# A change to a kernel

A Trainium2 kernel in raw Bass. Each change is traced through the code before it is run; then its result is given, and at the end why.

## The inputs

From the reference program:

~~~python
kernel_name = 'mk_gps_d1_gnn_r8_e12f5e'
~~~

The reference program's inputs, by name, type and shape:

~~~text
x: float32 [1250, 512]
src: int32 [41250]
dst: int32 [41250]
L0_gnn_W_self: float32 [512, 512]
L0_gnn_W_neigh: float32 [512, 512]
L0_gnn_b: float32 [512]
L0_mix_W_qkv: float32 [1536, 512]
L0_mix_b_qkv: float32 [1536]
L0_mix_W_out: float32 [512, 512]
L0_mix_b_out: float32 [512]
L0_ffn_router_w1: float32 [128, 512]
L0_ffn_router_b1: float32 [128]
L0_ffn_router_w2: float32 [8, 128]
L0_ffn_router_b2: float32 [8]
L0_ffn_norm_s_w: float32 [512]
L0_ffn_norm_s_b: float32 [512]
L0_ffn_norm_t_w: float32 [512]
L0_ffn_norm_t_b: float32 [512]
L0_ffn_sp_in_w: float32 [4, 1536, 512]
L0_ffn_sp_in_b: float32 [4, 1536]
L0_ffn_sp_out_w: float32 [4, 512, 512]
L0_ffn_sp_out_b: float32 [4, 512]
L0_ffn_tq_w: float32 [4, 512, 512]
L0_ffn_tq_b: float32 [4, 512]
L0_ffn_tk_w: float32 [4, 512, 512]
L0_ffn_tk_b: float32 [4, 512]
L0_ffn_tv_w: float32 [4, 512, 512]
L0_ffn_tv_b: float32 [4, 512]
L0_ffn_tp_w: float32 [4, 512, 512]
L0_ffn_tp_b: float32 [4, 512]
L0_ffn_cross_in_w: float32 [1536, 512]
L0_ffn_cross_in_b: float32 [1536]
L0_ffn_cross_out_w: float32 [512, 512]
L0_ffn_cross_out_b: float32 [512]
L0_ffn_norm_mlp_w: float32 [512]
L0_ffn_norm_mlp_b: float32 [512]
L0_ffn_mlp_w1: float32 [2048, 512]
L0_ffn_mlp_b1: float32 [2048]
L0_ffn_mlp_w2: float32 [512, 2048]
L0_ffn_mlp_b2: float32 [512]
~~~

## The kernel

This version passes the check below. Parts that the changes do not touch are left out, as marked.

~~~python
import numpy as np
from contextlib import ExitStack
import concourse.bass as bass
from concourse import mybir
F32 = mybir.dt.float32
F32R = mybir.dt.float32r
F16 = mybir.dt.float16
BF16 = mybir.dt.bfloat16
I32 = mybir.dt.int32
ACT = mybir.ActivationFunctionType
ALU = mybir.AluOpType
AX = mybir.AxisListType
NODES, D, HEADS, EXPERTS = 1250, 512, 8, 4
HD = D // HEADS
SCALE = HD ** -0.5
TOK = 125
NT = NODES // TOK
FB = D // 128
NP = 418
TP = 3 * NP
EDGES = 2 * 20000 + NODES
ET = 125
CH = 3
NCH = EDGES // (ET * CH)
EPC = ET * CH
WIN = 32
NW = 40
DH = NT * WIN
WSHIFT = 512
MAGIC = 12582912.0
NEG = -3.0e38
EPS = 1e-5
MLPQ = 4
BLK = FB * 128
V_GNN, V_MIX, V_MIXO = 0, 4, 16
V_SW, V_SB, V_TW, V_TB = 20, 24, 28, 32
V_CIN, V_COUT, V_MW, V_MB, V_M1, V_M2, V_R1 = 36, 48, 52, 56, 60, 76, 80
NVEC = 81
def slots_of(lengths):
    out = []
    for n in lengths:
        out += [r % 3 for r in range(n)]
    return out
STRETCH = [8] + [3] * 4 + [4] + ([3] * 4 + [4]) * 3 + [8] * 4
SLOTS = slots_of(STRETCH)
def since(k):
    for d in range(1, k + 1):
        if SLOTS[k - d] == SLOTS[k]:
            return d
    return None
def since_in_loop(base, length, passes, r):
    return min(since(base + length * i + r) for i in range(passes))
W_GNN, W_MIX, W_MIXO = 0, 8, 20
W_SP, W_TP, W_CR, W_MLP = 24, 40, 56, 72
assert len(SLOTS) == W_MLP + 32
PROBS, PT = 6, 3
ROUTE_STEPS = 10
EDGE_KEYS, EDGE_INSIDE, EDGE_BOUNDS, EDGE_DONE = 9, 21, 25, 28
AGG_OF, AGG_BANK = [0, 2, 3, 4], [0, 0, 3, 0]
RING = 5
def score_plan(causal):
    plan, at = [], 0
    for n in range(2 * NT):
        g = (n % NT) // 2
        width = 2 * TOK * (g + 1) if causal else NODES
        count = -(-width // 512)
        banks = [(at + j) % RING for j in range(count)]
        if count == 3:
            odd = 2 if banks[2] == 0 else 0
            sizes = [418 if j == odd else 416 for j in range(3)]
        elif count == 2:
            sizes = [width // 2 // 2 * 2, width - width // 2 // 2 * 2]
        else:
            sizes = [width]
        first = [sum(sizes[:j]) for j in range(count)]
        pieces = list(zip(banks, first, sizes))
        plan.append((width, pieces))
        at = (at + count) % RING
    return plan
def runs_of(pieces):
    runs = []
    for bank, first, n in pieces:
        if runs and runs[-1][0] + runs[-1][1] == bank and runs[-1][3] == n:
            runs[-1][1] += 1
        else:
            runs.append([bank, 1, first, n])
    return runs
def build(nc, A, out):
    ctx = ExitStack()
    with ctx:
        def sem(name):
            return ctx.enter_context(nc.semaphore(name))
        place = {"end": -(-nc.sbuf_base // 64) * 64}
        def sb(name, shape, dt, pos=None):
            pos = place["end"] if pos is None else pos
            size = 2 if dt in (F16, BF16) else 4
            for s in shape[1:]:
                size *= s
            place["end"] = pos + -(-size // 64) * 64
            assert place["end"] <= nc.sbuf_usable_end, name
            return nc.alloc_sbuf_tensor_at(name, shape, dt, offset=pos)
        ident = sb("ident", [128, 128], F32)
# ... lines 103 to 182 left out
        v_tok = sb("v_tok", [TOK, NT, 2, 128], F32R)
        probs = sb("probs", [TOK, PROBS, NODES], F32)
        pt_hi = sb("pt_hi", [TOK, PT, 4 * TOK], F32R)
        pt_lo = sb("pt_lo", [TOK, PT, 4 * TOK], F32R)
        o_half = sb("o_half", [128, 2 * TOK], F32)
        stats = sb("stats", [TOK, PROBS, 8], F32)
        ps = ctx.enter_context(nc.psum_tensor("ps", [128, 8, 512], F32))
        d_x1 = nc.dram_tensor("d_x1", [TOK, NT, D], F32, kind="Internal").ap()
        d_xn = nc.dram_tensor("d_xn", [TOK, NT, D], F32, kind="Internal").ap()
        d_xt = nc.dram_tensor("d_xt", [2, 128, FB, TP], F32, kind="Internal").ap()
# ... lines 193 to 259 left out
        s_recip = sem("s_recip")
        s_prob = sem("s_prob")
        s_pt = sem("s_pt")
        s_pt_hi = sem("s_pt_hi")
        s_pt_lo = sem("s_pt_lo")
        s_pv = sem("s_pv")
        s_o_half = sem("s_o_half")
        s_o = sem("s_o")
        s_xc_hi = sem("s_xc_hi")
        s_xc_lo = sem("s_xc_lo")
# ... lines 270 to 281 left out
        TR1 = 12
        TR2 = TR1 + NT
        TR3 = TR2 + 12
        TR4 = TR3 + NT
        TR5 = TR4 + 12
        TR6 = TR5 + NT
        GAP = {0: 0, TR2: NT, TR4: 2 * NT}
        TRD = {0: 0, TR2: 12, TR4: 24}
        TB = [(0, 4), (4, 4), (8, 2)]
        ATT = [
            ("sp", W_SP, False), ("tp", W_TP, True), ("cr", W_CR, False)]
        NBATCH = [2 * sum(g + 1 if c else 5 for g in range(5)) for _, _, c in ATT]
        PLAN = [score_plan(c) for _, _, c in ATT]
        def before(a, n, of):
            return sum(of(PLAN[a][x][1]) for x in range(n))
        def so_far(a, i, n, of):
            return 4 * sum(before(x, 2 * NT, of) for x in range(a)) + before(a, 2 * NT, of) * i + before(a, n, of)
        runs_in = lambda pieces: len(runs_of(pieces))
        shifts_in = lambda pieces: int(len(runs_of(pieces)) > 1)
        BASE_B = [sum(4 * n for n in NBATCH[:a]) for a in range(3)]
        def batches(a):
            return [(g, b) for g in range(NT) for b in range(g % 5 + 1 if ATT[a][2] else 5)]
        def order(a, g):
            nb = g % 5 + 1 if ATT[a][2] else 5
            steps = [("t", b) for b in range(min(2, nb))]
            late = [n for n in (2 * g + 4, 2 * g + 5) if n < 2 * NT]
            for b in range(nb):
                if b in (0, 2) and late:
                    steps.append(("s", late.pop(0)))
                steps.append(("p", b))
                if b + 2 < nb:
                    steps.append(("t", b + 2))
            steps += [("s", n) for n in late]
            return steps
        block = ctx.enter_context(nc.Block())
        @block.sync
        def _(sp):
            sp.dma_start(src_i[:, :], A["src"].rearrange("(p e) -> p e", p=NCH)).then_inc(s_ld_edge, 16)
            sp.dma_start(dst_i[:, :], A["dst"].rearrange("(p e) -> p e", p=NCH)).then_inc(s_ld_edge, 16)
            x_dram = A["x"].rearrange("(t p) d -> p t d", p=TOK)
            sp.dma_start(tok_a[:, :, :], x_dram).then_inc(s_ld_x, 16)
            sp.dma_start(vecs[:, :], A["vecs"]).then_inc(s_ld_vec, 16)
            def weights(k, slot, ago, source):
                if ago is not None:
                    sp.wait_ge(s_w_split, k - ago + 1)
                sp.dma_start(w_raw[:, slot, :], source).then_inc(s_w_raw[slot], 16)
            def block_of(name, index):
                return A[name][bass.ds(index, 1), :, :].rearrange("o p n -> (o p) n")
            for j in range(8):
                weights(W_GNN + j, SLOTS[j], since(j), block_of("w_gnn", j))
# ... lines 332 to 351 left out
            sp.dma_start(tp_vecs[:, :], expert_vec("v_tp", e_tp)).then_inc(s_ld_ev, 16)
            for a, (name, base, _) in enumerate(ATT):
                first = {"sp": e_sp * 16, "tp": e_tp * 16, "cr": 0}[name]
                with sp.Fori(0, 4) as i:
# ... lines 356 to 386 left out
        def _(pool):
            pool.memset(ident[:, :], 0.0).then_inc(s_const, 1)
            pool.wait_ge(s_const, 1)
            pool.affine_select(out=ident[:, :], in_=ident[:, :], compare_op=ALU.not_equal, fill=1.0, base=0,
# ... lines 391 to 399 left out
            def carry_wait(column=20):
                pool.tensor_tensor(pool_tick[:, column:column + 1], pool_tick[:, 21:22], pool_tick[:, 22:23], ALU.add)
            pool.memset(pool_tick[:, :], 0.0).then_inc(s_const, 1)
            pool.wait_ge(s_const, 9)
            def split(k, slot, ago, count):
                pool.wait_ge(s_w_raw[slot], 16 * count)
                if ago is not None:
                    pool.wait_ge(s_w_used, k - ago + 1)
                carry_wait()
                pool.tensor_copy(w_hi[:, slot, :], w_raw[:, slot, :]).then_inc(s_w_hi, 1)
                pool.wait_ge(s_w_hi, k + 1)
                pool.tensor_tensor(w_lo[:, slot, :], w_raw[:, slot, :], f32(w_hi[:, slot, :]), ALU.subtract)\
                    .then_inc(s_w_split, 1)
            def nth(k):
                return SLOTS[:k + 1].count(SLOTS[k])
            def split_at(k):
                split(k, SLOTS[k], since(k), nth(k))
            def split_loop(base, length, i, r):
                per_pass = sum(x % 3 == r % 3 for x in range(length))
                split(base + length * i + r, r % 3, since_in_loop(base, length, 4, r), nth(base + r) + per_pass * i)
# ... lines 420 to 429 left out
            for a, (_, base, causal) in enumerate(ATT):
# ... lines 431 to 433 left out
                def prob(n, i):
                    pool.wait_ge(s_recip, 20 * (4 * a + i) + n + 1)
                    carry_wait(n)
                    p = probs[:, n % PROBS, 0:plan[n][0]]
                    pool.tensor_scalar(p, p, stats[:, n % PROBS, 7:8], 1.0, ALU.mult, ALU.mult).then_inc(s_prob, 1)
                with pool.Fori(0, 3) as i:
                    for n in range(10):
# ... lines 441 to 456 left out
        def _(act):
# ... lines 458 to 460 left out
            def ln_root(n):
                act.wait_ge(s_ln, 8 * n + 3)
                act.activation(ln_r[:, 1, :], ln_r[:, 0, :], ACT.Sqrt).then_inc(s_ln_sqrt, 1)
# ... lines 464 to 479 left out
            banks_to_feature(0, [(xa_hi, None, None)])
            act.activation(small[:, 6:7], small[:, 5:6], ACT.Copy).then_inc(s_win_free, 2)
            with act.Fori(0, NW // 2) as w2:
                for par in range(2):
# ... lines 484 to 487 left out
            for f in range(FB):
                act.wait_ge(s_agg_dve, 4 + 2 * f)
                act.activation(xb_hi[:, f, :], agg_tmp[:, :], ACT.Copy).then_inc(s_agg_act, 1)
            act.wait_ge(s_ld_vec, 16)
            for j in range(FB):
# ... lines 493 to 497 left out
            with act.Fori(0, 4) as i:
                def mix_in(dst, bank, r, s):
                    act.wait_ge(s_w_used, W_MIX + 3 * i + (r + 1))
                    act.activation(flat(dst[:, :]), wide(bank), ACT.Identity,
                                   bias=vecs[:, bass.ds(V_MIX + 4 * r + i, 1)]).then_inc(s, 1)
# ... lines 503 to 508 left out
                for b, (t0, nt) in enumerate(TB):
                    act.wait_ge(s_mtr, 6 * i + (b + 1))
                    act.activation(mix_kt[:, t0:t0 + nt, :], ps[0:TOK, 6 + b % 2, 0:nt * 128]
                                   .rearrange("p (t d) -> p t d", d=128), ACT.Copy).then_inc(s_mk_out, 1)
                act.wait_ge(s_mo, i + 1)
                act.activation(flat(xb_hi[:, bass.ds(i, 1), :].rearrange("p o n -> p (o n)")), wide(0), ACT.Copy)\
# ... lines 515 to 523 left out
            for a, (name, base, causal) in enumerate(ATT):
                plan = score_plan(causal)
                bias, b0 = {"sp": (sp_vecs, 0), "tp": (tp_vecs, 0), "cr": (vecs, V_CIN)}[name]
                if a == 0:
                    act.wait_ge(s_ld_ev, 32)
                nb, seq = NBATCH[a], batches(a)
                with act.Fori(0, 4) as i:
                    P = 4 * a + i
# ... lines 532 to 544 left out
                    ins.then_inc(s_q_hi, 1)
                    def exps(n):
                        if shifts_in(plan[n][1]):
                            act.wait_ge(s_rowmax, so_far(a, i, n + 1, shifts_in))
                        act.wait_ge(s_taken, so_far(a, i, n + 1, runs_in))
                        p, st = probs[:, n % PROBS, 0:plan[n][0]], stats[:, n % PROBS, :]
                        least = 2 if shifts_in(plan[n][1]) else 0
                        act.activation(p, p, ACT.Exp, scale=-1.0, bias=st[:, least:least + 1],
                                       accum_out=st[:, 4:5]).then_inc(s_exp, 1)
                    def half_out(g):
                        h = g // 5
                        last = max(m for m, (gg, b) in enumerate(seq) if gg == g)
                        act.wait_ge(s_pv, BASE_B[a] + nb * i + (last + 1))
                        if g >= 1:
                            act.wait_ge(s_o, 10 * P + g)
                        act.activation(o_half[64 * h:64 * h + 64, :], ps[64 * (1 - h):64 * (1 - h) + 64, 5, 0:2 * TOK],
                                       ACT.Copy).then_inc(s_o_half, 1)
                    exps(0)
                    act.wait_ge(s_w_used, base + 3 * i + 3)
                    act.activation(flat(v_feat[:, :]), wide(5), ACT.Identity,
                                   bias=bias[:, bass.ds(b0 + 8 + i, 1)]).then_inc(s_v, 1)
                    exps(1)
                    for b, (t0, nt) in enumerate(TB):
                        act.wait_ge(s_vtr, 3 * P + (b + 1))
                        src = ps[0:TOK, 6 + b % 2, 0:nt * 128].rearrange("p (t d) -> p t d", d=128)
                        for h in range(2):
                            ins = act.activation(v_tok[:, t0:t0 + nt, h, 64 * h:64 * h + 64],
                                                 src[:, :, 64 * h:64 * h + 64], ACT.Copy)
                        ins.then_inc(s_v_hi, 1)
                    exps(2)
                    exps(3)
                    m = 0
                    for g in range(NT):
                        for what, b in order(a, g):
                            if what == "s":
                                exps(b)
                            if what == "t":
                                act.wait_ge(s_pt, BASE_B[a] + nb * i + (m + 1))
                                if m >= PT:
                                    act.wait_ge(s_pv, BASE_B[a] + nb * i + (m - PT + 1))
                                act.activation(pt_hi[:, m % PT, :], ps[0:TOK, 6 + m % 2, 0:4 * TOK], ACT.Copy)\
                                    .then_inc(s_pt_hi, 1)
                                m += 1
                                if b == 0 and g >= 1:
                                    half_out(g - 1)
                    half_out(NT - 1)
                for j in range(FB):
                    act.wait_ge(s_o, 40 * (a + 1))
                    act.activation(xc_hi[:, j, :], feat[:, j, :], ACT.Copy).then_inc(s_xc_hi, 1)
                for j in range(FB):
                    if name == "sp":
                        act.wait_ge(s_xt_st, 32)
                        act.wait_ge(s_w_used, base + 12 + j + 1)
                        act.activation(flat(xb_hi[:, j, :]), wide(3 * (j % 2)), ACT.Identity,
                                       bias=sp_vecs[:, 12 + j:13 + j]).then_inc(s_pj_a, 1)
                    elif name == "tp":
                        act.wait_ge(s_pj_d, 4 + 3 * j + 2)
                        act.activation(xa_hi[:, j, :], proj_tmp[:, :], ACT.Copy).then_inc(s_pj_a, 1)
                    else:
                        act.wait_ge(s_w_used, base + 12 + j + 1)
                        act.wait_ge(s_xc_lo, 4 * (a + 1))
# ... lines 606 to 622 left out
        def _(dve):
# ... lines 624 to 628 left out
            dve.wait_ge(s_const, 2)
            dve.tensor_copy(identb[:, :], ident[:, :]).then_inc(s_constv, 1)
            def norm(n, src, dst):
                for t in range(NT):
# ... lines 633 to 639 left out
                v, r, q, h = (ln_r[:, x, :] for x in range(4))
                dve.tensor_scalar(v, ln_mv[:, :, 1], EPS, None, ALU.add).then_inc(s_ln, 1)
                dve.wait_ge(s_ln_sqrt, n + 1)
                dve.reciprocal(q, r).then_inc(s_ln, 1)
# ... lines 644 to 647 left out
                dve.wait_ge(s_ln, 8 * n + 6)
                dve.tensor_scalar(h, h, -0.5, 1.5, ALU.mult, ALU.add).then_inc(s_ln, 1)
                dve.wait_ge(s_ln, 8 * n + 7)
                dve.tensor_tensor(r, q, h, ALU.mult).then_inc(s_ln, 1)
                dve.wait_ge(s_ln, 8 * n + 8)
                for t in range(NT):
                    dve.tensor_scalar(dst[:, t, :], src[:, t, :], ln_mv[:, t, 0:1], ln_r[:, 1, t:t + 1],
                                      ALU.subtract, ALU.mult).then_inc(s_ln_done, 1)
            def banks_to_feature(base, targets):
                m = base
                for t0, nt in TB:
                    for f in range(FB):
# ... lines 660 to 662 left out
                        if targets[0][2] is None:
                            hi, lo = targets[0][:2]
                            dve.tensor_tensor(lo[:, f, span], src, f32(hi[:, f, span]), ALU.subtract).then_inc(s_tr_dve, 1)
                        else:
                            written = {TR2: 0, TR4: 24}[base] + len(targets) * (m - base)
# ... lines 668 to 682 left out
            done = [0]
            def step(ins):
                done[0] += 1
                ins.then_inc(s_edge, 1)
                dve.wait_ge(s_edge, done[0])
            dve.wait_ge(s_ld_edge, 32)
            dve.wait_ge(s_const, 8)
# ... lines 690 to 725 left out
            dve.tensor_copy(bounds_i[:, :], bounds_r[:, :, :].rearrange("o a w -> o (a w)")).then_inc(s_edge, 1)
            dve.wait_ge(s_edge, done[0])
            assert done[0] == EDGE_DONE
            dve.tensor_copy(small[:, 7:8], small[:, 5:6]).then_inc(s_hot_free, 2)
            count = dve.alloc_register("hot_count")
            dve.reg_mov(count, 0)
            def chunk_rows(w, p):
                n = dve.snap(count, min_val=0, max_val=NCH * NW)
                dve.wait_ge(s_hot_free, n + 1)
                for c in range(CH):
                    row = onehot[:, bass.ds((n % 2) * CH + c, 1), :].rearrange("p o n -> p (o n)")
                    low = low_t[:, bass.ds(p, 1), c:c + 1].rearrange("p o c -> p (o c)")
                    key = key_t[:, bass.ds(p, 1), c:c + 1].rearrange("p o c -> p (o c)")
                    dve.tensor_scalar(row[:, 0:ET], iota_h[0:ET, 0:ET], low, None, ALU.is_equal)
                    ins = dve.tensor_scalar(row[:, ET:ET + DH], iota_h[0:ET, :], win_key[0:ET, bass.ds(w, 1)], key,
                                            ALU.add, ALU.is_equal)
                ins.then_inc(s_hot, 1)
                dve.reg_add(count, count, 1)
# ... lines 744 to 751 left out
            dve.wait_ge(s_agg, 2)
            dve.tensor_scalar(flat(agg_tmp[:, :]), wide(3), 1.0, None, ALU.max).then_inc(s_agg_dve, 1)
            dve.wait_ge(s_agg_dve, 2)
            dve.reciprocal(inv_deg[:, :], agg_tmp[:, :]).then_inc(s_agg_dve, 1)
            for f in range(FB):
# ... lines 757 to 762 left out
                dve.wait_ge(s_agg_act, f + 1)
                dve.tensor_tensor(xb_lo[:, f, :], agg_tmp[:, :], f32(xb_hi[:, f, :]), ALU.subtract).then_inc(s_agg_dve, 1)
            dve.memset(context[:, :], 0.0)
            with dve.Fori(0, 4) as i:
# ... lines 767 to 781 left out
                one = lambda t: t[:, bass.ds(i, 1), :].rearrange("p o n -> p (o n)")
                dve.tensor_tensor(flat(one(xb_lo)), wide(0), flat(f32(one(xb_hi))), ALU.subtract).then_inc(s_mo_dve, 1)
            for j in range(FB):
                dve.wait_ge(s_w_used, W_MIXO + j + 1)
                dve.scalar_tensor_tensor(flat(feat[:, j, :]), wide(3 * (j % 2)), vecs[:, V_MIXO + j:V_MIXO + j + 1],
                                         flat(feat[:, j, :]), ALU.add, ALU.add).then_inc(s_mixout, 1)
            dve.wait_ge(s_x_again, 16)
            for t in range(NT):
                dve.wait_ge(s_tr, TR1 + t + 1)
                dve.tensor_tensor(tok_a[:, t, :], ps[0:TOK, 6 + t % 2, :], x_again[:, t, :], ALU.add).then_inc(s_x1, 1)
            dve.wait_ge(s_x1, NT)
            dve.memset(f32(xa_hi[:, :, NODES:TP]), 0.0)
# ... lines 794 to 801 left out
            dve.wait_ge(s_ld_router, 48)
            dve.tensor_tensor(route[:, 0:8], ps[0:1, 5, 16:24], router_b2[:, :], ALU.add).then_inc(s_route, 1)
            dve.wait_ge(s_route, 2)
            dve.tensor_reduce(route[:, 8:9], route[:, 0:8], AX.X, ALU.max, negate=True).then_inc(s_route, 1)
            dve.wait_ge(s_route_act, 2)
            dve.reciprocal(route[:, 10:11], route[:, 9:10]).then_inc(s_route, 1)
            dve.wait_ge(s_route, 4)
            dve.tensor_scalar(route[:, 24:32], route[:, 16:24], route[:, 10:11], None, ALU.mult).then_inc(s_route, 1)
            dve.wait_ge(s_route, 5)
            dve.tensor_reduce(route[:, 32:34], route[:, 24:32].rearrange("o (a n) -> o a n", a=2), AX.X, ALU.max)\
# ... lines 812 to 823 left out
            dve.wait_ge(s_route, 9)
            dve.tensor_scalar(route_i[:, :], route[:, 56:58], 100.0, None, ALU.add).then_inc(s_route, 1)
            banks_to_feature(TR2, [(xa_hi, xa_lo, V_SW, V_SB), (xb_hi, xb_lo, V_TW, V_TB)])
            for a, (name, base, causal) in enumerate(ATT):
# ... lines 828 to 832 left out
                with dve.Fori(0, 4) as i:
                    P = 4 * a + i
                    dve.wait_ge(s_k_hi, P + 1)
                    for h in range(2):
                        s = slice(64 * h, 64 * h + 64)
                        ins = dve.scalar_tensor_tensor(flat(k_lo[s, h, :]), ps[s, 0:3, 0:NP],
                                                       bias[s, bass.ds(b0 + i, 1)], flat(f32(k_hi[s, h, :])),
                                                       ALU.add, ALU.subtract)
                    ins.then_inc(s_k_half, 1)
                    dve.wait_ge(s_k_half, P + 1)
# ... lines 843 to 847 left out
                    for h in range(2):
                        s, o = slice(64 * h, 64 * h + 64), slice(64 * (1 - h), 64 * (1 - h) + 64)
                        ins = dve.scalar_tensor_tensor(flat(q_stack[o, h, :]), ps[s, 3:6, 0:NP],
                                                       bias[s, bass.ds(b0 + 4 + i, 1)], flat(f32(q_stack[s, h, :])),
                                                       ALU.add, ALU.subtract)
                    ins.then_inc(s_q_lo, 1)
                    def shift(n):
                        st = stats[:, n % PROBS, :]
                        if n >= PROBS:
                            last = max(m for m, (g, b) in enumerate(seq) if g == (n - PROBS) // 2)
                            dve.wait_ge(s_pt, BASE_B[a] + nb * i + (last + 1))
                        banks = 0
                        for x, (b, nbk, first, w) in enumerate(runs_of(plan[n][1])):
                            banks += nbk
                            dve.wait_ge(s_score, so_far(a, i, n, len) + banks)
                            o = probs[:, n % PROBS, first:first + nbk * w].rearrange("p (b n) -> p b n", b=nbk)
                            dve.tensor_scalar(o, ps[0:TOK, b:b + nbk, 0:w], -SCALE, None, ALU.mult, ALU.min,
                                              accum_out=st[:, x:x + 1]).then_inc(s_taken, 1)
                        if shifts_in(plan[n][1]):
                            dve.wait_ge(s_taken, so_far(a, i, n + 1, runs_in))
                            dve.tensor_tensor(st[:, 2:3], st[:, 0:1], st[:, 1:2], ALU.min).then_inc(s_rowmax, 1)
                    def recip(n):
                        st = stats[:, n % PROBS, :]
                        dve.wait_ge(s_exp, 20 * P + (n + 1))
                        dve.reciprocal(st[:, 7:8], st[:, 4:5]).then_inc(s_recip, 1)
                    def out_tiles(g):
                        s = slice(64 * (g // 5), 64 * (g // 5) + 64)
                        dve.wait_ge(s_o_half, 10 * P + (g + 1))
                        o = feat[s, bass.ds(i, 1), 2 * TOK * (g % 5):2 * TOK * (g % 5 + 1)].rearrange("p o n -> p (o n)")
                        dve.tensor_tensor(o, ps[s, 5, 0:2 * TOK], o_half[s, :], ALU.add).then_inc(s_o, 1)
                    shift(0)
                    recip(0)
                    shift(1)
                    for b, (t0, nt) in enumerate(TB):
                        dve.wait_ge(s_v_hi, 3 * P + (b + 1))
                        src = ps[0:TOK, 6 + b % 2, 0:nt * 128].rearrange("p (t d) -> p t d", d=128)
                        for h in range(2):
                            s, o = slice(64 * h, 64 * h + 64), slice(64 * (1 - h), 64 * (1 - h) + 64)
                            ins = dve.tensor_tensor(v_tok[:, t0:t0 + nt, h, o], src[:, :, s],
                                                    f32(v_tok[:, t0:t0 + nt, h, s]), ALU.subtract)
                        ins.then_inc(s_v_lo, 1)
                    recip(1)
                    shift(2)
                    recip(2)
                    shift(3)
                    m, late = 0, [3]
                    for g in range(NT):
                        for what, b in order(a, g):
                            if what == "s":
                                shift(b)
                                while late:
                                    recip(late.pop(0))
                                late.append(b)
                            if what == "t":
                                dve.wait_ge(s_pt_hi, BASE_B[a] + nb * i + (m + 1))
                                if m >= PT:
                                    dve.wait_ge(s_pv, BASE_B[a] + nb * i + (m - PT + 1))
                                dve.tensor_tensor(pt_lo[:, m % PT, :], ps[0:TOK, 6 + m % 2, 0:4 * TOK],
                                                  f32(pt_hi[:, m % PT, :]), ALU.subtract).then_inc(s_pt_lo, 1)
                                m += 1
                                if b == 0 and g >= 1:
                                    out_tiles(g - 1)
                        while late and late[0] <= 2 * g + 3:
                            recip(late.pop(0))
                    out_tiles(NT - 1)
                for j in range(FB):
                    dve.wait_ge(s_xc_hi, 4 * a + j + 1)
                    dve.tensor_tensor(xc_lo[:, j, :], feat[:, j, :], f32(xc_hi[:, j, :]), ALU.subtract)\
                        .then_inc(s_xc_lo, 1)
                for j in range(FB):
                    bank = wide(3 * (j % 2))
                    if name == "sp":
                        dve.wait_ge(s_pj_a, j + 1)
                        dve.scalar_tensor_tensor(flat(xb_lo[:, j, :]), bank, sp_vecs[:, 12 + j:13 + j],
                                                 flat(f32(xb_hi[:, j, :])), ALU.add, ALU.subtract).then_inc(s_pj_d, 1)
                    if name == "tp":
                        dve.wait_ge(s_w_used, base + 12 + j + 1)
                        if j:
                            dve.wait_ge(s_pj_d, 4 + 3 * j)
                        dve.scalar_tensor_tensor(flat(proj_tmp[:, :]), bank, tp_vecs[:, 12 + j:13 + j],
                                                 flat(f32(xa_hi[:, j, :])), ALU.add, ALU.add).then_inc(s_pj_d, 1)
                        dve.wait_ge(s_pj_d, 4 + 3 * j + 1)
                        dve.tensor_tensor(proj_tmp[:, :], proj_tmp[:, :], f32(xa_lo[:, j, :]), ALU.add).then_inc(s_pj_d, 1)
                        dve.wait_ge(s_pj_a, 4 + j + 1)
                        dve.tensor_tensor(xa_lo[:, j, :], proj_tmp[:, :], f32(xa_hi[:, j, :]), ALU.subtract)\
                            .then_inc(s_pj_d, 1)
            dve.wait_ge(s_xn_back, 16)
            for t in range(NT):
                dve.wait_ge(s_tr, TR3 + t + 1)
                dve.tensor_tensor(tok_a[:, t, :], ps[0:TOK, 6 + t % 2, :], tok_b[:, t, :], ALU.add).then_inc(s_x1, 1)
            dve.memset(feat[:, :, :], 0.0).then_inc(s_zero, 1)
            dve.wait_ge(s_x1, 2 * NT)
# ... lines 940 to 942 left out
            with dve.Fori(0, MLPQ) as i:
                for r in range(4):
                    dve.wait_ge(s_gelu, 4 * i + (r + 1))
                    dve.tensor_copy(xb_hi[:, r, :], mlp_tmp[:, r % 2, :]).then_inc(s_hid_hi, 1)
                    dve.wait_ge(s_hid_hi, 4 * i + (r + 1))
                    dve.tensor_tensor(xb_lo[:, r, :], mlp_tmp[:, r % 2, :], f32(xb_hi[:, r, :]), ALU.subtract)\
                        .then_inc(s_hid, 1)
                for r in range(4):
                    dve.wait_ge(s_w_used, W_MLP + 8 * i + (4 + r + 1))
                    f = flat(feat[:, r, :])
                    dve.tensor_tensor(f, wide(3 * (r % 2)), f, ALU.add).then_inc(s_acc, 1)
            dve.wait_ge(s_x1_back, 16)
            for t in range(NT):
                dve.wait_ge(s_tr, TR5 + t + 1)
                dve.tensor_tensor(tok_a[:, t, :], ps[0:TOK, 6 + t % 2, :], tok_a[:, t, :], ALU.add).then_inc(s_sum2, 1)
                dve.wait_ge(s_sum2, t + 1)
                dve.tensor_tensor(tok_b[:, t, :], tok_a[:, t, :], tok_b[:, t, :], ALU.add).then_inc(s_final, 1)
        @block.tensor
        def _(pe):
            def linear(k, slot, x_hi, x_lo, bank, first=True, last=True):
                pe.wait_ge(s_w_split, k + 1)
                parts = ((w_hi, x_hi), (w_hi, x_lo), (w_lo, x_hi))
                for c in range(FB):
                    for n, (w, x) in enumerate(parts):
                        for p in range(3):
                            ins = pe.matmul(ps[:, bank + p, 0:NP], w[:, slot, 128 * c:128 * c + 128],
                                            x[:, c, NP * p:NP * p + NP], start=(first and c == 0 and n == 0),
                                            stop=(last and c == FB - 1 and n == 2))
                ins.then_inc(s_w_used, 1)
            def to_feature(base, norm_no, src):
                m = base
                for t0, nt in TB:
                    pe.wait_ge(s_ln_done, NT * norm_no + t0 + nt)
                    for f in range(FB):
                        if m - base >= 2:
                            pe.wait_ge(s_tr_dve, TRD[base] + (m - base) - 1)
                        for t in range(nt):
                            ins = pe.transpose(ps[:, 6 + m % 2, t * TOK:(t + 1) * TOK],
                                               src[:, t0 + t, 128 * f:128 * f + 128], ident[0:TOK, 0:TOK])
                        ins.then_inc(s_tr, 1)
                        m += 1
            def to_nodes(base, readers, read_base):
                for t in range(NT):
                    if t >= 2:
                        pe.wait_ge(readers, read_base + t - 1)
                    for f in range(FB):
                        ins = pe.transpose(ps[0:TOK, 6 + t % 2, 128 * f:128 * f + 128],
                                           feat[:, f, t * TOK:(t + 1) * TOK], ident[:, :])
                    ins.then_inc(s_tr, 1)
# ... lines 992 to 1008 left out
            pe.reg_mov(count, 0)
            def chunk_counts(bank, first, last):
                n = pe.snap(count, min_val=0, max_val=NCH * NW)
                pe.wait_ge(s_hot, n + 1)
                for c in range(CH):
                    row = onehot[:, bass.ds((n % 2) * CH + c, 1), :].rearrange("p o n -> p (o n)")
                    ins = pe.matmul(ps[0:ET, bank, 0:DH], row[:, 0:ET], row[:, ET:ET + DH],
                                    start=(first and c == 0), stop=(last and c == CH - 1), skip_group_check=True)
                ins.then_inc(s_hot_free, 1)
                if last:
                    pe.matmul(ps[0:1, 4, 0:1], identb[:, 0:1], identb[:, 0:1], start=True, stop=True).then_inc(s_win, 1)
                pe.reg_add(count, count, 1)
# ... lines 1021 to 1031 left out
            def aggregate(f, bank):
                for t in range(NT):
                    for p in range(3):
                        ins = pe.matmul(ps[:, bank + p, 0:NP], tok_a[:, t, 128 * f:128 * f + 128],
                                        adj[:, t, NP * p:NP * p + NP], start=(t == 0), stop=(t == NT - 1))
                ins.then_inc(s_agg, 1)
# ... lines 1038 to 1106 left out
            for a, (name, base, causal) in enumerate(ATT):
# ... lines 1108 to 1117 left out
                with pe.Fori(0, 4) as i:
                    P = 4 * a + i
                    linear(base + 3 * i, 0, xa_hi, xa_lo, 0)
                    linear(base + 3 * i + 1, 1, q_hi_src, q_lo_src, 3)
                    def scores(n):
                        h, t = n // NT, n % NT
                        for j, (b, first, w) in enumerate(plan[n][1]):
                            users = [(x, y) for x in range(n) for y, (b0, nbk, _, _) in enumerate(runs_of(plan[x][1]))
                                     if b0 <= b < b0 + nbk]
                            if users:
                                x, y = users[-1]
                                pe.wait_ge(s_taken, so_far(a, i, x, runs_in) + (y + 1))
                            masked = causal and j == len(plan[n][1]) - 1
                            query = q_stack[:, h, t * TOK:(t + 1) * TOK]
                            pe.matmul(ps[0:TOK, b, 0:w], query, k_hi[:, h, first:first + w], start=True, stop=False)
                            if masked:
                                off = TOK * (1 - t % 2)
                                pe.matmul(ps[0:TOK, b, w - 2 * TOK:w], identb[0:TOK, 0:TOK],
                                          causal_mask[:, off:off + 2 * TOK], start=False, stop=False,
                                          skip_group_check=True)
                            pe.matmul(ps[0:TOK, b, 0:w], query, k_lo[:, h, first:first + w], start=False, stop=True)\
                                .then_inc(s_score, 1)
                    pe.wait_ge(s_k_lo, P + 1)
                    pe.wait_ge(s_q_lo, P + 1)
                    scores(0)
                    linear(base + 3 * i + 2, 2, xa_hi, xa_lo, 5)
                    scores(1)
                    for b, (t0, nt) in enumerate(TB):
                        pe.wait_ge(s_v, P + 1)
                        if b == 2:
                            pe.wait_ge(s_v_lo, 3 * P + 1)
                        for t in range(nt):
                            ins = pe.transpose(ps[0:TOK, 6 + b % 2, 128 * t:128 * t + 128],
                                               v_feat[:, (t0 + t) * TOK:(t0 + t + 1) * TOK], ident[:, :])
                        ins.then_inc(s_vtr, 1)
                    scores(2)
                    scores(3)
                    pe.wait_ge(s_v_lo, 3 * P + 3)
                    m = 0
                    done = 0
                    for g in range(NT):
                        h = g // 5
                        kts = 2 * len([1 for gg, _ in seq if gg == g])
                        for what, b in order(a, g):
                            if what == "s":
                                scores(b)
                            if what == "t":
                                if b == 0:
                                    pe.wait_ge(s_prob, 20 * P + (2 * g + 2))
                                if m >= 2:
                                    pe.wait_ge(s_pt_lo, BASE_B[a] + nb * i + (m - 1))
                                for x in range(4):
                                    kt, n = 2 * b + x // 2, 2 * g + x % 2
                                    ins = pe.transpose(ps[0:TOK, 6 + m % 2, x * TOK:(x + 1) * TOK],
                                                       probs[:, n % PROBS, kt * TOK:(kt + 1) * TOK], ident[0:TOK, 0:TOK])
                                ins.then_inc(s_pt, 1)
                                m += 1
                            if what == "p":
                                pe.wait_ge(s_pt_lo, BASE_B[a] + nb * i + (done + 1))
                                if b == 0 and g >= 1:
                                    pe.wait_ge(s_o, 10 * P + g)
                                for x in range(2):
                                    kt = 2 * b + x
                                    for part in (pt_hi, pt_lo):
                                        ins = pe.matmul(ps[:, 5, 0:2 * TOK], v_tok[:, kt, h, :],
                                                        part[:, done % PT, 2 * TOK * x:2 * TOK * (x + 1)],
                                                        start=(kt == 0 and part is pt_hi),
                                                        stop=(kt == kts - 1 and part is pt_lo))
                                ins.then_inc(s_pv, 1)
                                done += 1
                    pe.wait_ge(s_o, 10 * P + 10)
                pe.wait_ge(s_xc_lo, 4 * (a + 1))
                for j in range(FB):
                    if j >= 2:
                        if name == "sp":
                            pe.wait_ge(s_pj_d, j - 1)
                        elif name == "tp":
                            pe.wait_ge(s_pj_d, 4 + 3 * (j - 2) + 1)
                        else:
                            pe.wait_ge(s_pj_a, 8 + j - 1)
                    linear(base + 12 + j, SLOTS[base + 12 + j], xc_hi, xc_lo, 3 * (j % 2))
            pe.wait_ge(s_pj_a, 12)
            to_nodes(TR3, s_x1, NT)
            to_feature(TR4, 3, tok_b)
            pe.wait_ge(s_tmp, 36)
            with pe.Fori(0, MLPQ) as i:
# ... lines 1204 to 1207 left out
                for r in range(4):
                    if r < 2:
                        pe.wait_ge(s_gelu, 4 * i + (r + 3))
                    else:
                        pe.wait_ge(s_acc, 4 * i + (r - 1))
                    if r == 0:
# ... lines 1214 to 1217 left out
def kernel(**inputs):
# ... lines 1219 to 1221 left out
    def blocks(w):
        o, n = w.shape[-2:]
        w = w.reshape(-1, o // 128, 128, n // 512, 4, 128)
        return w.transpose(0, 1, 3, 5, 4, 2)
    def flat(b):
        return np.ascontiguousarray(b).reshape(-1, 128, BLK)
    def columns(v):
        return np.swapaxes(v.reshape(v.shape[:-1] + (-1, 128)), -1, -2)
    def kqv(w):
        q, k, v = np.split(w, 3, axis=-2)
        return np.concatenate([k, q, v], axis=-2)
    def kqv_b(v):
        q, k, w = np.split(v, 3, axis=-1)
        return np.concatenate([k, q, w], axis=-1)
# ... lines 1236 to 1261 left out
    aps = {n: nc.dram_tensor("in_" + n, a.shape, mybir.dt.from_np(a.dtype), kind="ExternalInput").ap()
           for n, a in arrays.items()}
    out = nc.dram_tensor("out", [NODES, D], F32, kind="ExternalOutput").ap()
# ... lines 1265 to 1268 left out
~~~

## The check

Each version is built for the chip and then run in the instruction-level simulator with its race detector on. The run must end, and the outputs must be finite and agree with the reference within bounds. A version can fail by a data race, a semaphore race, a deadlock, NaN or inf, wrong values, a read of memory that it has not written, or a refusal by the build. The simulator fills memory that was never written with NaN and refuses most reads of bytes that still belong to an earlier tile. The race detector takes semaphore waits and drains, with what follows from them, as order. Queue order serves between TensorE's matmuls and transposes, except in the row-tile case below; on another engine it does not order a compute instruction's write after an earlier compute instruction's read, whatever the distance. It also counts as data races, when nothing orders them, two engines on one PSUM bank and 32-partition quadrant, reads included; two matmuls from different row tiles of one tiling mode into one bank and quadrant; and two Pool instructions in which different Q7 cores both read or both write the same 16 partitions, the cores being counted from each operand's start partition. A wait on an engine's compute instruction covers its earlier compute instructions. Most reads of SBUF or PSUM bytes last written under another tensor's name are refused, padding included.

## Change 1, to the kernel above

~~~diff
--- before.py
+++ after.py
@@ -53,11 +53,14 @@
 W_GNN, W_MIX, W_MIXO = 0, 8, 20
 W_SP, W_TP, W_CR, W_MLP = 24, 40, 56, 72
 assert len(SLOTS) == W_MLP + 32
-PROBS, PT = 6, 3
+PROBS, PT = 5, 4
 ROUTE_STEPS = 10
 EDGE_KEYS, EDGE_INSIDE, EDGE_BOUNDS, EDGE_DONE = 9, 21, 25, 28
 AGG_OF, AGG_BANK = [0, 2, 3, 4], [0, 0, 3, 0]
-RING = 5
+RING = 4
+OUT_BANK = 4
+T_BANK, T_BANKS = 5, 3
+AHEAD = 3
 def score_plan(causal):
     plan, at = [], 0
     for n in range(2 * NT):
@@ -291,6 +294,7 @@
         ATT = [
             ("sp", W_SP, False), ("tp", W_TP, True), ("cr", W_CR, False)]
         NBATCH = [2 * sum(g + 1 if c else 5 for g in range(5)) for _, _, c in ATT]
+        DELAY = [1, 0, 1]
         PLAN = [score_plan(c) for _, _, c in ATT]
         def before(a, n, of):
             return sum(of(PLAN[a][x][1]) for x in range(n))
@@ -301,18 +305,41 @@
         BASE_B = [sum(4 * n for n in NBATCH[:a]) for a in range(3)]
         def batches(a):
             return [(g, b) for g in range(NT) for b in range(g % 5 + 1 if ATT[a][2] else 5)]
-        def order(a, g):
-            nb = g % 5 + 1 if ATT[a][2] else 5
-            steps = [("t", b) for b in range(min(2, nb))]
-            late = [n for n in (2 * g + 4, 2 * g + 5) if n < 2 * NT]
-            for b in range(nb):
-                if b in (0, 2) and late:
-                    steps.append(("s", late.pop(0)))
-                steps.append(("p", b))
-                if b + 2 < nb:
-                    steps.append(("t", b + 2))
-            steps += [("s", n) for n in late]
+        def order(a):
+            seq, steps = batches(a), []
+            last = {g: m for m, (g, _) in enumerate(seq)}
+            def transposed(m):
+                if m < len(seq):
+                    steps.append(("t", m, *seq[m]))
+            for m in range(AHEAD):
+                transposed(m)
+            for m, (g, b) in enumerate(seq):
+                per_group = sum(x == g for x, _ in seq)
+                if b == per_group // 2 and 2 * g + 4 < 2 * NT:
+                    steps.append(("s", 2 * g + 4, g, b))
+                steps.append(("p", m, g, b))
+                if m == last[g]:
+                    if 2 * g + 5 < 2 * NT:
+                        steps.append(("s", 2 * g + 5, g, b))
+                    steps.append(("o", g, g, b))
+                transposed(m + AHEAD)
             return steps
+        def order_behind(a, delay):
+            steps, held = [], []
+            for step in order(a):
+                what, _, g, _ = step
+                while held and (what == "s" or what == "t" and held[0][1][1] <= 2 * g + 1):
+                    steps.append(held.pop(0)[1])
+                if what == "s" and delay:
+                    held.append([delay, step])
+                else:
+                    steps.append(step)
+                if what == "t":
+                    for h in held:
+                        h[0] -= 1
+                    while held and held[0][0] <= 0:
+                        steps.append(held.pop(0)[1])
+            return steps + [h[1] for h in held]
         block = ctx.enter_context(nc.Block())
         @block.sync
         def _(sp):
@@ -557,7 +584,7 @@
                         act.wait_ge(s_pv, BASE_B[a] + nb * i + (last + 1))
                         if g >= 1:
                             act.wait_ge(s_o, 10 * P + g)
-                        act.activation(o_half[64 * h:64 * h + 64, :], ps[64 * (1 - h):64 * (1 - h) + 64, 5, 0:2 * TOK],
+                        act.activation(o_half[64 * h:64 * h + 64, :], ps[64 * (1 - h):64 * (1 - h) + 64, OUT_BANK, 0:2 * TOK],
                                        ACT.Copy).then_inc(s_o_half, 1)
                     exps(0)
                     act.wait_ge(s_w_used, base + 3 * i + 3)
@@ -573,21 +600,17 @@
                         ins.then_inc(s_v_hi, 1)
                     exps(2)
                     exps(3)
-                    m = 0
-                    for g in range(NT):
-                        for what, b in order(a, g):
-                            if what == "s":
-                                exps(b)
-                            if what == "t":
-                                act.wait_ge(s_pt, BASE_B[a] + nb * i + (m + 1))
-                                if m >= PT:
-                                    act.wait_ge(s_pv, BASE_B[a] + nb * i + (m - PT + 1))
-                                act.activation(pt_hi[:, m % PT, :], ps[0:TOK, 6 + m % 2, 0:4 * TOK], ACT.Copy)\
-                                    .then_inc(s_pt_hi, 1)
-                                m += 1
-                                if b == 0 and g >= 1:
-                                    half_out(g - 1)
-                    half_out(NT - 1)
+                    for what, m, g, b in order_behind(a, DELAY[a]):
+                        if what == "s":
+                            exps(m)
+                        if what == "t":
+                            act.wait_ge(s_pt, BASE_B[a] + nb * i + (m + 1))
+                            if m >= PT:
+                                act.wait_ge(s_pv, BASE_B[a] + nb * i + (m - PT + 1))
+                            act.activation(pt_hi[:, m % PT, :], ps[0:TOK, T_BANK + m % T_BANKS, 0:4 * TOK], ACT.Copy)\
+                                .then_inc(s_pt_hi, 1)
+                        if what == "o":
+                            half_out(g)
                 for j in range(FB):
                     act.wait_ge(s_o, 40 * (a + 1))
                     act.activation(xc_hi[:, j, :], feat[:, j, :], ACT.Copy).then_inc(s_xc_hi, 1)
@@ -874,7 +897,7 @@
                         s = slice(64 * (g // 5), 64 * (g // 5) + 64)
                         dve.wait_ge(s_o_half, 10 * P + (g + 1))
                         o = feat[s, bass.ds(i, 1), 2 * TOK * (g % 5):2 * TOK * (g % 5 + 1)].rearrange("p o n -> p (o n)")
-                        dve.tensor_tensor(o, ps[s, 5, 0:2 * TOK], o_half[s, :], ALU.add).then_inc(s_o, 1)
+                        dve.tensor_tensor(o, ps[s, OUT_BANK, 0:2 * TOK], o_half[s, :], ALU.add).then_inc(s_o, 1)
                     shift(0)
                     recip(0)
                     shift(1)
@@ -890,26 +913,23 @@
                     shift(2)
                     recip(2)
                     shift(3)
-                    m, late = 0, [3]
-                    for g in range(NT):
-                        for what, b in order(a, g):
-                            if what == "s":
-                                shift(b)
-                                while late:
-                                    recip(late.pop(0))
-                                late.append(b)
-                            if what == "t":
-                                dve.wait_ge(s_pt_hi, BASE_B[a] + nb * i + (m + 1))
-                                if m >= PT:
-                                    dve.wait_ge(s_pv, BASE_B[a] + nb * i + (m - PT + 1))
-                                dve.tensor_tensor(pt_lo[:, m % PT, :], ps[0:TOK, 6 + m % 2, 0:4 * TOK],
-                                                  f32(pt_hi[:, m % PT, :]), ALU.subtract).then_inc(s_pt_lo, 1)
-                                m += 1
-                                if b == 0 and g >= 1:
-                                    out_tiles(g - 1)
-                        while late and late[0] <= 2 * g + 3:
-                            recip(late.pop(0))
-                    out_tiles(NT - 1)
+                    late = [3]
+                    for what, m, g, b in order(a):
+                        if what == "s":
+                            shift(m)
+                            while late:
+                                recip(late.pop(0))
+                            late.append(m)
+                        if what == "t":
+                            while late and late[0] <= 2 * g + 1:
+                                recip(late.pop(0))
+                            dve.wait_ge(s_pt_hi, BASE_B[a] + nb * i + (m + 1))
+                            if m >= PT:
+                                dve.wait_ge(s_pv, BASE_B[a] + nb * i + (m - PT + 1))
+                            dve.tensor_tensor(pt_lo[:, m % PT, :], ps[0:TOK, T_BANK + m % T_BANKS, 0:4 * TOK],
+                                              f32(pt_hi[:, m % PT, :]), ALU.subtract).then_inc(s_pt_lo, 1)
+                        if what == "o":
+                            out_tiles(g)
                 for j in range(FB):
                     dve.wait_ge(s_xc_hi, 4 * a + j + 1)
                     dve.tensor_tensor(xc_lo[:, j, :], feat[:, j, :], f32(xc_hi[:, j, :]), ALU.subtract)\
@@ -1153,39 +1173,32 @@
                     scores(2)
                     scores(3)
                     pe.wait_ge(s_v_lo, 3 * P + 3)
-                    m = 0
-                    done = 0
-                    for g in range(NT):
-                        h = g // 5
-                        kts = 2 * len([1 for gg, _ in seq if gg == g])
-                        for what, b in order(a, g):
-                            if what == "s":
-                                scores(b)
-                            if what == "t":
-                                if b == 0:
-                                    pe.wait_ge(s_prob, 20 * P + (2 * g + 2))
-                                if m >= 2:
-                                    pe.wait_ge(s_pt_lo, BASE_B[a] + nb * i + (m - 1))
-                                for x in range(4):
-                                    kt, n = 2 * b + x // 2, 2 * g + x % 2
-                                    ins = pe.transpose(ps[0:TOK, 6 + m % 2, x * TOK:(x + 1) * TOK],
-                                                       probs[:, n % PROBS, kt * TOK:(kt + 1) * TOK], ident[0:TOK, 0:TOK])
-                                ins.then_inc(s_pt, 1)
-                                m += 1
-                            if what == "p":
-                                pe.wait_ge(s_pt_lo, BASE_B[a] + nb * i + (done + 1))
-                                if b == 0 and g >= 1:
-                                    pe.wait_ge(s_o, 10 * P + g)
-                                for x in range(2):
-                                    kt = 2 * b + x
-                                    for part in (pt_hi, pt_lo):
-                                        ins = pe.matmul(ps[:, 5, 0:2 * TOK], v_tok[:, kt, h, :],
-                                                        part[:, done % PT, 2 * TOK * x:2 * TOK * (x + 1)],
-                                                        start=(kt == 0 and part is pt_hi),
-                                                        stop=(kt == kts - 1 and part is pt_lo))
-                                ins.then_inc(s_pv, 1)
-                                done += 1
-                    pe.wait_ge(s_o, 10 * P + 10)
+                    for what, m, g, b in order(a):
+                        h, kts = g // 5, 2 * sum(x == g for x, _ in seq)
+                        if what == "s":
+                            scores(m)
+                        if what == "t":
+                            if b == 0:
+                                pe.wait_ge(s_prob, 20 * P + (2 * g + 2))
+                            if m >= T_BANKS:
+                                pe.wait_ge(s_pt_lo, BASE_B[a] + nb * i + (m - T_BANKS + 1))
+                            for x in range(4):
+                                kt, n = 2 * b + x // 2, 2 * g + x % 2
+                                ins = pe.transpose(ps[0:TOK, T_BANK + m % T_BANKS, x * TOK:(x + 1) * TOK],
+                                                   probs[:, n % PROBS, kt * TOK:(kt + 1) * TOK], ident[0:TOK, 0:TOK])
+                            ins.then_inc(s_pt, 1)
+                        if what == "p":
+                            pe.wait_ge(s_pt_lo, BASE_B[a] + nb * i + (m + 1))
+                            if b == 0 and g >= 1:
+                                pe.wait_ge(s_o, 10 * P + g)
+                            for x in range(2):
+                                kt = 2 * b + x
+                                for part in (pt_hi, pt_lo):
+                                    ins = pe.matmul(ps[:, OUT_BANK, 0:2 * TOK], v_tok[:, kt, h, :],
+                                                    part[:, m % PT, 2 * TOK * x:2 * TOK * (x + 1)],
+                                                    start=(kt == 0 and part is pt_hi),
+                                                    stop=(kt == kts - 1 and part is pt_lo))
+                            ins.then_inc(s_pv, 1)
                 pe.wait_ge(s_xc_lo, 4 * (a + 1))
                 for j in range(FB):
                     if j >= 2:
~~~

### Trace

1. The diff, in order.
 - Constants: `PROBS, PT = 5, 4`, `RING = 4`, `OUT_BANK = 4`, `T_BANK, T_BANKS = 5, 3`, `AHEAD = 3`. They touch slots of probs, stats, pt_hi and pt_lo, and the split of the PSUM banks.
 - `DELAY = [1, 0, 1]`; `order(a)` now spans a whole pass, and `order_behind` postpones "s" steps.
 - ScalarE: `half_out` reads OUT_BANK, and the loop follows `order_behind`.
 - VectorE: `out_tiles` reads OUT_BANK, and the loop follows `order(a)`, with `recip` flushed before a "t".
 - TensorE: the loop follows `order(a)`, and `pe.wait_ge(s_o, 10 * P + 10)` is removed at the end of the pass.

2. Space. `probs` falls from 30000 to 25000 bytes per partition. `pt_hi` and `pt_lo` grow from 6000 to 8000 each. Stats shrink a little. The total falls.

3. Score plan at RING 4, width 1250. n=0 takes banks 0,1,2 with sizes 418,416,416, so the runs are bank 0 and banks 1-2. n=1 takes 3,0,1, with runs 3 and 0-1. n=2 takes 2,3,0, where `odd = 2` gives 416,416,418 and runs 2-3 and 0. n=3 takes 1,2,3, with runs 1 and 2-3. Never more than two runs, so stats columns 0 and 1 suffice. Causal widths 750 and 1000 also give at most two. `scores` waits on `s_taken` of the last user of each bank, computed from the same plan.

4. Does reuse of a probs slot hold at PROBS 5? `shift(5)` reuses slot 0 and waits for the last batch of group `(5 - 5) // 2 = 0`, m=4, hence s_pt at 5. TensorE issues t4 during m=1, before s5 after p4. `shift(7)` reuses slot 2, group 1, last m=9, s_pt at 10; t9 is issued at m=6 and s7 after p9. Stats slots follow, since the b=0 transposes waited on `s_prob`, 2g+2. This closes.

5. Transpose buffers. `pt_hi[:, m % 4]` is rewritten after `s_pv` reaches m-3, covering the batch four back; TensorE issues that "p" before t(m). PSUM banks 5-7 rotate by m%3, with `s_pt_lo` at m-2 covering the batch three back. VectorE increments it after its own read and after `s_pt_hi` from ScalarE. Both readers are therefore covered.

6. Does the first spatial pass (a=0, 5 batches per group) run to its end? TensorE: t0 t1 t2 p0 t3 p1 t4 s4 p2 t5 p3 t6 p4 s5 o0 t7 p5 ... t5 needs four probabilities. Scores 2 and 3 came earlier, and VectorE executes `recip(3)` after `shift(4)`, whose scores precede t5. ScalarE with delay 1 does t5, then exps(4); VectorE needs s_exp for n=4 only at s5. t10 needs prob 5: `recip(5)` comes at s6, and exps(5) came after t7. At the tail, t45 flushes `recip(19)`, and exps(19) followed t42. No cycle appears in this pass.

7. Removed wait. Within a pass, the first "p" of group g keeps `pe.wait_ge(s_o, 10 * P + g)`, guarding OUT_BANK for g=1 to 9. After the last group nothing on TensorE waits for group 9's readers. ScalarE `half_out(9)` waits for the last `s_pv` and reads partitions 0-63 of bank 4. VectorE `out_tiles(9)` waits for `s_o_half`, 10P+10, reads partitions 64-127 of bank 4, and brings s_o to 10P+10.

8. What does TensorE do next? Pass i+1 begins `linear(base + 3 * i, 0, xa_hi, xa_lo, 0)` on banks 0-2, then `linear(base + 3 * i + 1, 1, q_hi_src, q_lo_src, 3)` on banks 3, 4, 5. The second writes all 128 partitions of bank 4. Each `linear` waits only on `s_w_split`.

9. Could `s_w_split` bring the order indirectly? Pool's `split` waits on `s_w_raw` and `s_w_used`; the weight load waits on `s_w_split`; `prob` waits on `s_recip`. Even prob(19) precedes the final "p" steps. Parts of Pool's and SP's loops are left out, but no printed link leads from `s_o` 10P+10 to that split. `s_q_lo` and `s_k_lo` do follow `out_tiles(9)` on VectorE's queue, but TensorE awaits them after the Q matmuls.

10. Banks 0-3 at the pass boundary are safe: t45 waited for `s_prob` 20, which follows all `s_taken`. Banks 5-7 are safe by the last `s_pt_lo`. Bank 4 alone is open. The Trainium skill's PSUM page says two engines on one bank and quadrant collide, and the hardware neither arbitrates nor stalls. Thirty-six K matmuls make a real overlap unlikely, but elapsed time is not an order for this detector. In the first spatial pass boundary, P=0 to 1, the Q write and the bank 4 reads are unordered. After the fourth pass `s_xc_lo` supplies the missing order through `s_o` at 40*(a+1), so only boundaries between passes are exposed.

11. The causal passes, a=1. Group sizes are 1,2,3,4,5,1,2,3,4,5, so m=10..14 is g=4, m=15 is g=5, m=16,17 is g=6. At m=13 (g=4, b=3) `order` emits p13 and then `transposed(16)`, which is ("t", 16, 6, 0). TensorE there waits for `s_prob` at 20P+14, meaning n=12 and n=13.

12. Is n=13 scored by then? s12 comes at m=12 (b == 2). s13 is `2 * g + 5` for g=4, emitted only at m=14, the last of the group. TensorE would wait for prob(13) ahead of `scores(13)` in its own queue, and prob(13) needs recip, exp, shift and those scores. This is a hang on every schedule if the temporal stage is reached. Other crossings are sound: t15 at m=12 needs n=11, emitted in g=3; t18 at m=15 follows s15.

13. Remaining places. `order_behind` only moves ScalarE's exps later. `o_half` reuse keeps its `s_o` wait. In the next pass the first pt_hi and v_tok writes follow `s_pt` and `s_vtr`, hence earlier TensorE reads. No new operand has an illegal memory: PSUM sources go to ScalarE and VectorE only.

14. Two faults stand. The temporal stage would hang at t16, but it comes after all four spatial passes. The spatial stage already holds, at its first pass boundary, the unordered write of bank 4 by the Q projection against `half_out(9)` and `out_tiles(9)`, which the detector is sure to see as unordered on any schedule. The forecast is a data race, with the hang as the next most likely first report.

Verdict before the run: it fails with a data race (chance of passing: 3 in 100).

### Result

The version failed with a data race.

~~~text
PsumBankConflict: PSUM bank conflict (core 0): PE WRITE(ps) and the earlier Activation READ(ps) both use PSUM bank 4, partitions 0-31, and nothing orders them: the earlier instruction is Activation instruction #215 and engine PE is only synchronized with Activation instructions through #214.
Prior Instruction I-2246 : ACT Activation wait:S[s_o]>=R[Activation_tmp_2243] out=[dt.float32@o_half_126_set+16000:[[250, 64], [1, 250]]] in=[dt.float32@ps_set+2048:[[4096, 64], [1, 250]], 0, 1, 0] func=ActivationFunctionType.Copy  update:S[s_o_half]++1
Current Instruction I-7624 :  PE Matmult out=[dt.float32@ps_set+2048:[[4096, 128], [1, 418]]] in=[dt.float32r@xa_hi_60_set+418:[[5016, 128], [1, 418]], dt.float32r@w_hi_58_set+512:[[1536, 128], [1, 128]]] start_tensor_calc=True stop_tensor_calc=False tile_size=(128, 128) tile_position=(0, 0) 
~~~

## Trying a fix

Steps 7 to 10 found it: Activation #215 is `half_out` reading bank 4, partitions 0-31, while PE, synchronized through #214, writes it in the Q `linear`. Restoring `pe.wait_ge(s_o, 10 * P + 10)` orders both readers. Step 12's t16 cycle is mended too.

~~~diff
--- before.py
+++ after.py
@@ -309,7 +309,11 @@
             seq, steps = batches(a), []
             last = {g: m for m, (g, _) in enumerate(seq)}
+            waiting = []
             def transposed(m):
                 if m < len(seq):
-                    steps.append(("t", m, *seq[m]))
+                    waiting.append(m)
+                while waiting and last.get(seq[waiting[0]][0] - 2, -AHEAD) <= m - AHEAD:
+                    x = waiting.pop(0)
+                    steps.append(("t", x, *seq[x]))
             for m in range(AHEAD):
                 transposed(m)
@@ -1200,4 +1204,5 @@
                                                     stop=(kt == kts - 1 and part is pt_lo))
                             ins.then_inc(s_pv, 1)
+                    pe.wait_ge(s_o, 10 * P + 10)
                 pe.wait_ge(s_xc_lo, 4 * (a + 1))
                 for j in range(FB):
~~~

The wait puts both bank 4 readers before the next pass. In the causal passes t16 now waits until m=14, after `scores(13)`, and t17 follows it; p13 has freed the `pt_hi` slot of t17, and `s_pt_lo` guards its bank. The other passes keep their order. `s_o` reaches 10P+10 from steps already issued, so no new cycle appears. Some risk remains in left-out lines and in the later stages that the first fault hid. Chance of passing: 87 in 100.

The patched version passed the check.

The run confirms that both hunks together let every stage end with outputs in bounds; the patched version was not run on a chip. The wait cures the bank 4 fault, but at the end of the pass it also holds back the K matmuls on banks 0 to 2, an overlap given up. A wait between K and Q could keep it. Neither hunk was tested alone, so the hang that the `transposed` hunk removes was never seen in a run.

## Why change 1 failed

The rule is the check's: two engines on one PSUM bank and quadrant need an order, reads included. Before the change `pe.wait_ge(s_o, 10 * P + 10)` gave it, with the output in bank 5, also under the Q write.

The PSUM page agrees: where two engines access one bank and quadrant at the same time, the reads mostly return wrong data. The hazard is real on a chip, though the 36 K matmuls make actual overlap unlikely; not run.

The trace in hindsight. Steps 7 and 8 decided it. Step 9 rested partly on left-out Pool and SP lines; the message settles that doubt, since nothing had synchronized TensorE with that ScalarE read. The VectorE half of step 10 was not reported.

The hang of steps 11 and 12 recounts correctly, but no run showed it. In the patched version t16 (g = 6) is held until `last[4]`, which is m = 14. Score 13 is appended there before `transposed(17)` releases t16 and then t17. The passing run agrees with that order.

To carry over. When a rewritten loop drops a wait at the end of a pass, list the PSUM banks whose last accesses that wait covered, then find the next pass's first access to each bank by another engine, and what orders the two. A multi-bank projection may reach the bank before any later wait does.
